# Reordered tail schedules of the Pool, Scalar, Vector and Tensor engines in the fused decoder layer, with the first tile-table step split in two

A Trainium2 kernel in raw Bass, reviewed for correctness before it was run.

## The reference

~~~python
import numpy as np
import jax
import jax.numpy as jnp
def _softmax(x, axis=-1):
    return jax.nn.softmax(x, axis=axis)
def _gelu(x):
    return jax.nn.gelu(x, approximate=True)
def _silu(x):
    return jax.nn.silu(x)
def _sigmoid(x):
    return jax.nn.sigmoid(x)
def _layernorm(x, axis=-1, eps=1e-05):
    m = jnp.mean(x, axis=axis, keepdims=True)
    v = jnp.var(x, axis=axis, keepdims=True)
    return (x - m) / jnp.sqrt(v + eps)
def _scatter_add(tgt, idx, src, axis=0):
    return tgt.at[idx].add(src)
def _segment_sum(src, seg, n):
    return jax.ops.segment_sum(src, seg, n)
kernel_name = 'mk_decoder_postln_d1_seqx_r4_be1f2b'
def setup_inputs(seed: int=0):
    np.random.seed(seed)
    _w = jnp.asarray
    def _rec_inputs():
        import jax
        import jax.numpy as jnp
        _rk = jax.random.key(seed)
        x = -0.0002928 + 1 * jax.random.normal(jax.random.fold_in(_rk, 1), (16, 128, 256), jnp.float32)
        _lenS = 128 - jax.random.randint(jax.random.fold_in(_rk, 7), (16,), 0, max(1, 128 // 4) + 1, jnp.int32)
        _lenS2 = 128 - jax.random.randint(jax.random.fold_in(_rk, 8), (16,), 0, max(1, 128 // 4) + 1, jnp.int32)
        _ctx_1024P = jax.random.normal(jax.random.fold_in(_rk, 11), (16, 16, 256), jnp.float32)
        _ctx_1024c = jax.random.dirichlet(jax.random.fold_in(_rk, 511), 0.3 * jnp.ones((16,), jnp.float32), (16, 128))
        _ctx_1024t = jnp.einsum('bsk,bkd->bsd', _ctx_1024c, _ctx_1024P)
        _ctx_1024t = _ctx_1024t * jax.lax.rsqrt(jnp.mean(jnp.square(_ctx_1024t)) + 1e-12) * 0.953939
        ctx_1024 = -1.39393e-06 + 0.999914 * (_ctx_1024t + 0.3 * jax.random.normal(jax.random.fold_in(_rk, 611), (16, 128, 256), jnp.float32))
        return (x, ctx_1024)
    x, ctx_1024 = _rec_inputs()
    def _L0_attn_setup():
        import jax, jax.numpy as jnp
        import numpy as np
        B, N, C, H = (4, 2048, 256, 16)
        D = C // H
        EPS = 1e-05
        key = jax.random.key(seed)
        ks = jax.random.split(key, 10)
        s = 1.0 / np.sqrt(C)
        return {'x': jax.random.normal(ks[0], (B, N, C), jnp.float32), 'Wq': jax.random.uniform(ks[1], (C, C), jnp.float32, -s, s), 'bq': jax.random.uniform(ks[2], (C,), jnp.float32, -s, s), 'Wk': jax.random.uniform(ks[3], (C, C), jnp.float32, -s, s), 'bk': jax.random.uniform(ks[4], (C,), jnp.float32, -s, s), 'Wv': jax.random.uniform(ks[5], (C, C), jnp.float32, -s, s), 'bv': jax.random.uniform(ks[6], (C,), jnp.float32, -s, s), 'Wo': jax.random.uniform(ks[7], (C, C), jnp.float32, -s, s), 'bo': jax.random.uniform(ks[8], (C,), jnp.float32, -s, s), 'ln_g': jnp.ones((C,), jnp.float32), 'ln_b': jnp.zeros((C,), jnp.float32)}
    _L0_attn_all = _L0_attn_setup()
    _L0_attn_in = {k: v for k, v in _L0_attn_all.items() if k in ('Wq', 'bq', 'Wk', 'bk', 'Wv', 'bv', 'Wo', 'bo', 'ln_g', 'ln_b')}
    del _L0_attn_all
    def _L0_xattn_setup():
        import jax, jax.numpy as jnp
        import numpy as np
        D_MODEL = 256
        N_HEADS = 16
        D_KEYS = D_MODEL // N_HEADS
        key = jax.random.key(seed)
        ks = jax.random.split(key, 11)
        B, L, S = (2, 512, 512)
        inp = {'queries': jax.random.normal(ks[0], (B, L, D_MODEL), dtype=jnp.float32), 'keys': jax.random.normal(ks[1], (B, S, D_MODEL), dtype=jnp.float32), 'values': jax.random.normal(ks[2], (B, S, D_MODEL), dtype=jnp.float32), 'Wq': jax.random.normal(ks[3], (D_MODEL, D_MODEL), dtype=jnp.float32) / np.sqrt(D_MODEL), 'bq': jax.random.normal(ks[4], (D_MODEL,), dtype=jnp.float32) / np.sqrt(D_MODEL), 'Wk': jax.random.normal(ks[5], (D_MODEL, D_MODEL), dtype=jnp.float32) / np.sqrt(D_MODEL), 'bk': jax.random.normal(ks[6], (D_MODEL,), dtype=jnp.float32) / np.sqrt(D_MODEL), 'Wv': jax.random.normal(ks[7], (D_MODEL, D_MODEL), dtype=jnp.float32) / np.sqrt(D_MODEL), 'bv': jax.random.normal(ks[8], (D_MODEL,), dtype=jnp.float32) / np.sqrt(D_MODEL), 'Wo': jax.random.normal(ks[9], (D_MODEL, D_MODEL), dtype=jnp.float32) / np.sqrt(D_MODEL), 'bo': jax.random.normal(ks[10], (D_MODEL,), dtype=jnp.float32) / np.sqrt(D_MODEL)}
        return inp
    _L0_xattn_all = _L0_xattn_setup()
    _L0_xattn_in = {k: v for k, v in _L0_xattn_all.items() if k in ('Wq', 'bq', 'Wk', 'bk', 'Wv', 'bv', 'Wo', 'bo')}
    del _L0_xattn_all
    def _L0_ffn_setup():
        import jax, jax.numpy as jnp
        import numpy as np
        B, S, D = (2, 256, 256)
        E, H, K, G = (8, 512, 2, 64)
        key = jax.random.key(seed)
        ks = jax.random.split(key, 5)
        return {'x': jax.random.normal(ks[0], (B, S, D), jnp.float32), 'wg1': jax.random.normal(ks[1], (D, G), jnp.float32) * 0.02, 'bg1': jnp.zeros((G,), jnp.float32), 'wg2': jax.random.normal(ks[2], (G, E), jnp.float32) * 0.02, 'w_in': jax.random.uniform(ks[3], (E, D, H), jnp.float32, -1.0 / D, 1.0 / D), 'w_out': jax.random.uniform(ks[4], (E, H, D), jnp.float32, -1.0 / H, 1.0 / H)}
    _L0_ffn_all = _L0_ffn_setup()
    _L0_ffn_in = {k: v for k, v in _L0_ffn_all.items() if k in ('wg1', 'bg1', 'wg2', 'w_in', 'w_out')}
    del _L0_ffn_all
    return {'x': x, 'ctx_1024': ctx_1024, 'L0_attn_Wq': _L0_attn_in['Wq'], 'L0_attn_bq': _L0_attn_in['bq'], 'L0_attn_Wk': _L0_attn_in['Wk'], 'L0_attn_bk': _L0_attn_in['bk'], 'L0_attn_Wv': _L0_attn_in['Wv'], 'L0_attn_bv': _L0_attn_in['bv'], 'L0_attn_Wo': _L0_attn_in['Wo'], 'L0_attn_bo': _L0_attn_in['bo'], 'L0_attn_ln_g': _L0_attn_in['ln_g'], 'L0_attn_ln_b': _L0_attn_in['ln_b'], 'L0_xattn_Wq': _L0_xattn_in['Wq'], 'L0_xattn_bq': _L0_xattn_in['bq'], 'L0_xattn_Wk': _L0_xattn_in['Wk'], 'L0_xattn_bk': _L0_xattn_in['bk'], 'L0_xattn_Wv': _L0_xattn_in['Wv'], 'L0_xattn_bv': _L0_xattn_in['bv'], 'L0_xattn_Wo': _L0_xattn_in['Wo'], 'L0_xattn_bo': _L0_xattn_in['bo'], 'L0_ffn_wg1': _L0_ffn_in['wg1'], 'L0_ffn_bg1': _L0_ffn_in['bg1'], 'L0_ffn_wg2': _L0_ffn_in['wg2'], 'L0_ffn_w_in': _L0_ffn_in['w_in'], 'L0_ffn_w_out': _L0_ffn_in['w_out']}
def reference(x, ctx_1024, L0_attn_Wq, L0_attn_bq, L0_attn_Wk, L0_attn_bk, L0_attn_Wv, L0_attn_bv, L0_attn_Wo, L0_attn_bo, L0_attn_ln_g, L0_attn_ln_b, L0_xattn_Wq, L0_xattn_bq, L0_xattn_Wk, L0_xattn_bk, L0_xattn_Wv, L0_xattn_bv, L0_xattn_Wo, L0_xattn_bo, L0_ffn_wg1, L0_ffn_bg1, L0_ffn_wg2, L0_ffn_w_in, L0_ffn_w_out):
    import jax
    import jax.numpy as jnp
    def _L0_attn_ref(x, Wq, bq, Wk, bk, Wv, bv, Wo, bo, ln_g, ln_b):
        import jax, jax.numpy as jnp
        import numpy as np
        B, N, C, H = (4, 2048, 256, 16)
        D = C // H
        EPS = 1e-05
        b, n, c = x.shape
        q = x @ Wq.T + bq
        k = x @ Wk.T + bk
        v = x @ Wv.T + bv
        split = lambda z: z.reshape(b, n, H, D).transpose(0, 2, 1, 3)
        q, k, v = (split(q), split(k), split(v))
        q = jax.nn.softmax(q, axis=-1)
        k = jax.nn.softmax(k, axis=-2)
        state = jnp.einsum('bhnd,bhne->bhde', k, v)
        out = jnp.einsum('bhnd,bhde->bhne', q, state)
        out = out.transpose(0, 2, 1, 3).reshape(b, n, c)
        mu = out.mean(-1, keepdims=True)
        var = out.var(-1, keepdims=True)
        out = (out - mu) * jax.lax.rsqrt(var + EPS) * ln_g + ln_b
        return out @ Wo.T + bo
    def _L0_xattn_ref(queries, keys, values, Wq, bq, Wk, bk, Wv, bv, Wo, bo):
        import jax, jax.numpy as jnp
        import numpy as np
        D_MODEL = 256
        N_HEADS = 16
        D_KEYS = D_MODEL // N_HEADS
        B, L, _ = queries.shape
        S = keys.shape[1]
        H, E = (N_HEADS, D_KEYS)
        scale = E ** (-0.5)
        q = (queries @ Wq.T + bq).reshape(B, L, H, E)
        k = (keys @ Wk.T + bk).reshape(B, S, H, E)
        v = (values @ Wv.T + bv).reshape(B, S, H, E)
        scores = jnp.einsum('blhe,bshe->bhls', q, k)
        attn = jax.nn.softmax(scores * scale, axis=-1)
        out = jnp.einsum('bhls,bshe->blhe', attn, v).reshape(B, L, H * E)
        return out @ Wo.T + bo
    def _L0_ffn_ref(x, wg1, bg1, wg2, w_in, w_out):
        import jax, jax.numpy as jnp
        import numpy as np
        B, S, D = (2, 256, 256)
        E, H, K, G = (8, 512, 2, 64)
        b, s, d = x.shape
        xt = x.reshape(-1, d)
        n = xt.shape[0]
        g = jax.nn.gelu(xt @ wg1 + bg1, approximate=False)
        logits = g @ wg2
        probs = jax.nn.softmax(logits, axis=-1)
        top_vals, top_idx = jax.lax.top_k(probs, K)
        gates = jnp.zeros_like(probs).at[jnp.arange(n)[:, None], top_idx].set(top_vals)
        h = jax.nn.gelu(jnp.einsum('nd,edh->enh', xt, w_in), approximate=False)
        o = jnp.einsum('enh,ehd->end', h, w_out)
        y = jnp.einsum('ne,end->nd', gates, o)
        return y.reshape(b, s, d)
    x = _layernorm(x + _L0_attn_ref(x, L0_attn_Wq, L0_attn_bq, L0_attn_Wk, L0_attn_bk, L0_attn_Wv, L0_attn_bv, L0_attn_Wo, L0_attn_bo, L0_attn_ln_g, L0_attn_ln_b), axis=-1)
    x = _layernorm(x + _L0_xattn_ref(x, ctx_1024, ctx_1024, L0_xattn_Wq, L0_xattn_bq, L0_xattn_Wk, L0_xattn_bk, L0_xattn_Wv, L0_xattn_bv, L0_xattn_Wo, L0_xattn_bo), axis=-1)
    x = _layernorm(x + _L0_ffn_ref(x, L0_ffn_wg1, L0_ffn_bg1, L0_ffn_wg2, L0_ffn_w_in, L0_ffn_w_out), axis=-1)
    return x
_drawn_inputs = setup_inputs
def setup_inputs(seed=0):
    import zlib
    import numpy as np
    out = dict(_drawn_inputs(seed))
    spreads = {'L0_attn_ln_g': (1.0, 0.2), 'L0_attn_ln_b': (0.0, 0.1), 'L0_ffn_bg1': (0.0, 2.0)}
    factors = {'L0_attn_bq': 8.0,
     'L0_attn_bk': 64.0,
     'L0_xattn_bq': 4.539,
     'L0_xattn_bk': 64.0,
     'L0_ffn_wg1': 26.192,
     'L0_ffn_wg2': 8.0,
     'L0_ffn_w_in': 8.0,
     'L0_ffn_w_out': 8.0}
    for name, (base, spread) in spreads.items():
        noise = np.random.default_rng([zlib.crc32(name.encode()), seed]).standard_normal(out[name].shape)
        drawn = base * np.exp(spread * noise) if base else spread * noise
        out[name] = jnp.asarray(drawn.astype(out[name].dtype))
    for name, factor in factors.items():
        out[name] = (out[name] * factor).astype(out[name].dtype)
    return out
~~~

## The kernel before

This version passed the check below.

Parts that the change does not touch are left out, as marked.

~~~python
from contextlib import ExitStack
import numpy as np
import concourse.bass as bass
from concourse import mybir
f32 = mybir.dt.float32
f16 = mybir.dt.float16
bf16 = mybir.dt.bfloat16
ACT = mybir.ActivationFunctionType
ALU = mybir.AluOpType
AX = mybir.AxisListType
NB, S, D = 16, 128, 256
NH, DH = 16, 16
NE, HID, G = 8, 512, 64
P = 128
KC = D // P
HC = HID // P
WSCALE = 256.0
PSCALE = 64.0
EPS = 1e-5
GT = 2
EARLY = 10
EDGE = (0, EARLY, 14, NB)
NG = len(EDGE) - 1
HALVES = 2
TW = HALVES * P
UNITS = (2 * NB * S + NE * (P - 1)) // P
SMALL = NE + (UNITS - NE) % 2
BIG = (UNITS - SMALL) // HALVES
MAXT = BIG + SMALL
FULL = -(-(2 * S * EARLY - NE * (TW - 1)) // TW)
MID = -(-(2 * S * NB - NE * (TW - 1)) // TW)
NX = 7
AHEAD = MAXT - BIG
CAP = NB * S + TW
RW = D + 6
RB, RG, RI = D, D + 2, D + 4
SPARE = MAXT * TW
# ... lines 38 to 42 left out
def decoder_layer(nc, x, ctx, wpack, rows, vecs, wg1, bg1, wg2, w_in, w_out, out):
    bkt = nc.dram_tensor("bkt", (NE * CAP + TW, RW), f32).ap()
    parts = nc.dram_tensor("parts", (SPARE + 2 * NB * S, D), f32).ap()
    es = ExitStack()
    with es:
        def sb(name, shape, dt=f32):
            return es.enter_context(nc.sbuf_tensor(name, shape, dt))
        def pair(name, shape, dt=f32):
            return [sb(f"{name}{i}", shape, dt) for i in range(2)]
        def sem(name):
            return es.enter_context(nc.semaphore(name))
# ... lines 54 to 71 left out
        XC = pair("XC", [P, 2 * KC, P])
        XCTh = pair("XCTh", [P, 2 * KC, P], f16)
        XCTl = pair("XCTl", [P, 2 * KC, P], f16)
        XB = pair("XB", [P, D])
        QV = pair("QV", [P, 2 * D])
        qmax = pair("qmax", [P, NH])
        QS = pair("QS", [P, D])
        QE = pair("QE", [P, D])
# ... lines 80 to 83 left out
        KE = pair("KE", [P, KC, P])
        ksum = pair("ksum", [P, KC])
        krec = pair("krec", [P, KC])
        QKT = pair("QKT", [P, 2 * KC, P])
        ST = pair("ST", [P, KC, P])
        OT = pair("OT", [P, KC, P])
# ... lines 90 to 93 left out
        R = pair("R", [P, 2, D])
# ... lines 95 to 99 left out
        QM = pair("QM", [P, KC, 2, P])
        QMb = [t[:].bitcast(bf16)[:, :, :, 1:2 * P:2] for t in QM]
        K2b = [t[:].bitcast(bf16)[:, :, 1:2 * P:2] for t in K2]
        NM = pair("NM", [P, 4, 32], bf16)
        MT = pair("MT", [P, P], bf16)
        EW = sb("EW", [P, NE, 2, 2048], f16)
        LS = pair("LS", [P, KC, P])
        RS = pair("RS", [P, KC, P])
        NT = pair("NT", [P, 2, KC, P])
        O2T = [t[:, 0, :, :] for t in NT]
        REC = sb("REC", [P, NB, RW])
        X2T = pair("X2T", [P, KC, P])
        rows_all = sb("rows_all", [P, NB, D])
        EX = [rows_all[:, 8 * p:8 * p + 8, :].rearrange("q b d -> q (b d)")
              .rearrange("q (u j t) -> q u j t", u=4, j=4) for p in range(2)]
        TX = [rows_all[:].rearrange("p b d -> p (b d)")[:, HALVES * RW * k:HALVES * RW * (k + 1)]
              .rearrange("p (f w) -> p f w", f=HALVES) for k in range(NX)]
        XR = [scratch[:, EARLY * P + D * k:EARLY * P + D * (k + 1)] for k in range(3)] + [sb("XR3", [P, D])[:]]
# ... lines 118 to 122 left out
        GG = scratch[:, 0:EARLY // 2 * P].rearrange("g (m t) -> g m t", t=P)
        L = sb("L", [P, NB, NE])
        LE = sb("LE", [P, NB, NE])
# ... lines 126 to 130 left out
        LG = sb("LG", [P, EARLY, NE])
        PLC = sb("PLC", [P, EARLY + 1, NE])
# ... lines 133 to 178 left out
        PT = [EW[:, 2 * k:2 * k + 2, :, :].rearrange("q e l n -> q (e l n)").bitcast(f32)
              .rearrange("q (b d) -> q b d", b=NB) for k in range(2)]
        EWF = [scratch[:, 2048 + 1024 * p:3072 + 1024 * p] for p in range(2)]
        TXh = [t[:].bitcast(f16).rearrange("p (c t) -> p c t", c=KC) for t in (QS[0], QS[1])]
        TXl = [t[:].bitcast(f16).rearrange("p (c t) -> p c t", c=KC) for t in (XB[0], XB[1])]
        HF = [scratch[:, 1024 * k:1024 * k + 1024].rearrange("p (h t) -> p h t", h=HC) for k in range(2)]
        HH = [t[:].bitcast(f16).rearrange("p (h t) -> p h t", h=HC) for t in QV]
        HL = [t[:].rearrange("p k d -> p (k d)").bitcast(f16).rearrange("p (h t) -> p h t", h=HC) for t in R]
        Y = [t[:].rearrange("p c t -> p (c t)").rearrange("p (f d) -> p f d", f=HALVES) for t in QKT]
# ... lines 188 to 192 left out
        bank = [es.enter_context(nc.psum_tensor(f"bank{i}", [P, 512], f32)) for i in range(8)]
# ... lines 194 to 245 left out
        NAT_BANK, SC_BANK = (0, 7, 6, 5), (2, 1, 4, 3)
        LGP = [bank[(7, 5, 5)[g]][:, 0:(EDGE[g + 1] - EDGE[g]) * NE] for g in range(NG)]
        PLP = [bank[(6, 4, 4)[g]][:, 256:256 + (EDGE[g + 1] - EDGE[g] + 1) * NE] for g in range(NG)]
# ... lines 249 to 360 left out
        def _(pool):
# ... lines 362 to 412 left out
            def scatter(n):
# ... lines 414 to 416 left out
                pool.nop(nofuse=True)
                pool.indirect_dma_start(bkt, bass.IndirectOffsetOnAxis(ap=dest[:, k, b:b + 1], axis=0), REC[:, b, :], None)\
                    .then_inc(s_scat[group(b)], 16)
            def emit(step, b, p, half):
# ... lines 421 to 445 left out
                if step == "n1":
# ... lines 447 to 449 left out
                    norm(1, p, b, R1[p], X1[p][:], s_x1)
                if step == "x1b":
                    pool.wait_ge(s_bo2_fold, 1)
                    if past(b, 4):
# ... lines 454 to 457 left out
                    pool.tensor_tensor(XR[b % 4], X1[p][:], rowb[:, RO2:RO2 + D], ALU.add)\
                        .then_inc(s_x1b, 1)
                if step == "nr":
                    pool.wait_ge(s_cstb, 6)
                    pool.wait_ge(s_nt, b + 1)
                    pool.tensor_scalar(NT[p][:, 1, :, :], NT[p][:, 1, :, :], -1.0, 2.0, ALU.mult, ALU.add).then_inc(s_two, 1)
                    pool.wait_ge(s_two, b + 1)
                    pool.tensor_tensor(O2T[p], O2T[p], NT[p][:, 1, :, :], ALU.mult).then_inc(s_o2T, 1)
                if step in ("pw1", "pw2"):
                    power(int(step[-1]), p, b)
                if step == "n2":
                    norm(2, p, b, R2[p], REC[:, b, 0:D], s_x2)
                if step == "sc":
                    scatter(b)
                if step == "past_ex":
                    pool.wait_ge(s_ex, 4 * b + 4)
                if step == "past_sc":
                    pool.wait_ge(s_sc, 4 * b + 4)
                if step == "past_nat":
                    pool.wait_ge(s_nat, 4 * b + 4)
                if step == "past_pv":
                    pool.wait_ge(s_pv, 4 * b + 4)
                if step == "past_mT":
                    pool.wait_ge(s_mT, b + 1)
            pipeline("qs:0 xb:0 qn:0 qs:1 xb:1 qn:1 pw0:0 n1:0 qs:2 xb:2 x1b:0",
                     "pw0/2 qn/1 n1/2 xb/0 x1b/2 n2/5 nr/4 qs/0", emit,
                     "pw0:13 qn:14 n1:13 xb:15 x1b:13 n2:10 nr:11 qs:15 "
                     "pw0:14 qn:15 n1:14 x1b:14 n2:11 nr:12 pw0:15 "
                     "pw1:15 sc:0 sc:1 x1b:15 sc:2 sc:3 past_mT:14 pw2:12 sc:4 sc:5 past_sc:14 sc:6 sc:7 past_nat:15 sc:8 sc:9 past_ex:14 sc:10 "
                     "pw2:13 sc:11 sc:12 past_mT:15 sc:13 sc:14 past_sc:15 sc:15 sc:16 past_ex:15 pw2:14 sc:17 past_pv:15 sc:18 sc:19 pw2:15 "
                     "sc:20 sc:21 sc:22 sc:23 sc:24 sc:25 sc:26 sc:27 sc:28 sc:29 sc:30 sc:31")
            def put(t):
                pool.wait_ge(s_home, t + 1)
                for f in range(halves(t)):
                    pool.wait_ge(s_y, upto(t) + f + 1)
                    pool.nop(nofuse=True)
                    pool.indirect_dma_start(parts, bass.IndirectOffsetOnAxis(ap=home[:, t, f:f + 1], axis=0),
                                            Y[t % 2][:, f, :], None).then_inc(s_put[t % 2][f], 16)
            for t in range(MAXT):
                put(t)
            def sum_of_choices(g):
                rows = slice(GT * g, GT * g + GT)
                pool.wait_ge(s_yld[g], 32)
                pool.tensor_tensor(rows_all[:, rows, :], PT[0][:, rows, :], PT[1][:, rows, :], ALU.add).then_inc(s_fadd, 1)
            for g in range(NB // GT):
                rows = slice(GT * g, GT * g + GT)
                if g % 2 == 0:
                    sum_of_choices(g + 1)
                pool.wait_ge(s_fve, g + 1)
                pool.tensor_tensor(frs[:, rows], fve[:, rows], neghalf[:, 0:GT], ALU.pow).then_inc(s_frs, 1)
        @block.scalar
        def _(act):
# ... lines 510 to 530 left out
            def emit(step, b, p, half):
# ... lines 532 to 600 left out
                if step[:-1] == "ex":
# ... lines 602 to 605 left out
                    act.activation(EX[p][:, u, :, :], chunks(bank[SC_BANK[u]], 4), ACT.Exp, scale=DH ** -0.5)\
                       .then_inc(s_ex, 1)
                if step == "lns":
                    act.wait_ge(s_pv, 4 * b + 4)
                    act.activation(LS[p][:], bank[B_PV][:, D:2 * D].rearrange("p (c t) -> p c t", c=KC), ACT.Ln).then_inc(s_ln, 1)
                if step == "rec":
                    act.wait_ge(s_ln, b + 1)
                    if past(b, 2):
                        act.wait_ge(s_nt, b - 1)
                    act.activation(RS[p][:], LS[p][:], ACT.Exp, scale=-1.0).then_inc(s_rec, 1)
                if step == "gelu":
                    gate_hidden(EDGE[b], EDGE[b + 1])
                if step == "back":
                    act.preload_act_table_set("natural_log_exp_and_others")
                if step == "exps":
                    act.wait_ge(s_off, b + 1)
                    rows = slice(EDGE[b], EDGE[b + 1])
                    act.activation(LE[:, rows, :], L[:, rows, :], ACT.Exp).then_inc(s_le, 1)
                if step == "second":
                    act.wait_ge(s_gap, b + 1)
                    rows = slice(EDGE[b], EDGE[b + 1])
                    act.activation(second[:, rows], gap[:, rows], ACT.Exp).then_inc(s_second, 1)
                if step == "lcp":
                    act.wait_ge(s_l_ps, 1)
                    copy(LG[:].rearrange("p b e -> p (b e)"), LGP[0], s_lcp)
                if step == "pcp":
                    act.wait_ge(s_cnt_ps, 1)
                    copy(PLC[:].rearrange("p b e -> p (b e)"), PLP[0], s_pcp)
                if step == "high":
                    tile_high(b)
                if step == "X2T":
                    act.wait_ge(s_x2T, b + 1)
                    if past(b, 2):
                        act.wait_ge(s_gh, b // 2)
                    copy(X2T[p][:], chunks(bank[B_X2], KC), s_x2sb)
                if step == "gcp" and b % 2:
                    act.wait_ge(s_gh, half + 1)
                    if b >= EARLY:
                        act.wait_ge(s_l_ps, 1)
                    copy(GG[:, half % (EARLY // 2), :], bank[B_GH][:, 0:P], s_gcp)
                if step == "ewh" and b >= 1:
                    e, q = (b - 1) // 2, (b - 1) % 2
                    act.wait_ge(s_ewld[q], 16 * (e + 1))
                    act.activation(EW_v[:, e, 0, q, :], EWF[q], ACT.Copy, scale=WSCALE).then_inc(s_ewh, 1)
            pipeline("XCTh:0 wh:1 XCTh:1 wh:2 qe:0 ke:0 gw:0 qkT:0 qe:1 ke:1 OT:0 K2:0 V2:0 XCTh:2 qkT:1 X1T:0 qe:2 ke:2 OT:1 QM0:0 ewh:1",
                     "ex0/4 ex1/4 ex2/4 ex3/4 XCTh/0 qkT/1 X2T/6 K2/2 X1T/2 MTc/3 V2/2 lns/4 rec/4 ewh/1 "
                          "gcp/6 OT/1 qe/0 ke/0 QM0/2", emit,
                     "ex0:11 ex1:11 ex2:11 ex3:11 XCTh:15 qkT:14 X2T:9 K2:13 X1T:13 MTc:12 V2:13 lns:11 rec:11 ewh:14 gcp:9 OT:14 "
                     "qe:15 ke:15 QM0:13 gelu:0 back:0 lcp:0 "
                     "ex0:12 ex1:12 ex2:12 ex3:12 exps:0 qkT:15 X2T:10 K2:14 X1T:14 MTc:13 V2:14 second:0 lns:12 rec:12 OT:15 "
                     "pcp:0 QM0:14 ewh:15 "
                     "ex0:13 ex1:13 ex2:13 ex3:13 K2:15 X2T:11 lns:13 rec:13 gcp:11 X1T:15 MTc:14 V2:15 ewh:16 QM0:15 "
                     "ex0:14 ex1:14 ex2:14 ex3:14 MTc:15 lns:14 rec:14 ex0:15 X2T:12 ex1:15 ex2:15 ex3:15 "
                     "lns:15 rec:15 X2T:13 gcp:13 gelu:1 X2T:14 exps:1 X2T:15 second:1 gcp:15 gelu:2 high:0 "
                     "exps:2 second:2 high:1")
            act.preload_act_table(ACT.Gelu)
            def hidden(t):
                act.wait_ge(s_up, t + 1)
                if t >= 2:
                    act.wait_ge(s_hl, upto(t - 1))
                    act.wait_ge(s_dn, t - 1)
                n = halves(t)
                hc = HC // n
                for g in range(n):
                    for dst, signal in ((HF, s_hf), (HH, s_hh)):
                        act.activation(dst[t % 2][:, hc * g:hc * g + hc, 0:n * P], chunks(bank[2 * (t % 2) + g], hc, n * P),
                                       ACT.Gelu, scale=2.0 / WSCALE).then_inc(signal, 1)
            hidden(0)
            for t in range(MAXT):
                if t == FULL - 1:
                    tile_high(FULL)
                if t + 2 < MAXT and t + 2 != FULL:
                    tile_high(t + 2)
                if t + 1 < MAXT:
                    hidden(t + 1)
# ... lines 681 to 693 left out
        def _(dve):
# ... lines 695 to 771 left out
            def second_gate(g):
                rows = groups[g]
                dve.wait_ge(s_second, g + 1)
                dve.tensor_tensor(REC[:, rows, RG + 1], second[:, rows], REC[:, rows, RG], ALU.mult).then_inc(s_rec_ok, 1)
            def destinations(g):
                rows = groups[g]
# ... lines 778 to 787 left out
                small(dve.tensor_reduce(dest_f[:, :, rows], spick[:, :, rows, :], AX.X, ALU.add))
                dve.tensor_copy(dest[:, :, rows], dest_f[:, :, rows]).then_inc(s_dest, 1)
                if g == NG - 1:
                    small(dve.tensor_copy(total[:], place[:, n, :]))
# ... lines 792 to 801 left out
            def tables_experts(lo, hi, n, hit):
# ... lines 803 to 807 left out
                small(dve.tensor_scalar(texp[:, lo:hi], texp_f[:, lo:hi], float(NE - 1), None, ALU.min))
            def tables(lo, hi, part=None):
                n = hi - lo
                hit = passed[:, lo:hi, :] if lo else passed0[:]
                rows = halves(lo) * P
                if part != 1:
                    tables_experts(lo, hi, n, hit)
                if part == 0:
                    return
                small(dve.scalar_tensor_tensor(origin[:, 0:NE], start[:], -float(rows), ecap[:], ALU.mult, ALU.add))
                if lo:
                    small(dve.scalar_tensor_tensor(origin[:, 0:NE], used[:], float(TW), origin[:, 0:NE], ALU.mult, ALU.add))
                small(dve.tensor_tensor(hit, along[:, 0:NE + 1].unsqueeze(1).to_broadcast([P, n, NE + 1]),
                                        texp_f[:, lo:hi].unsqueeze(2).to_broadcast([P, n, NE + 1]), ALU.is_equal))
                small(dve.tensor_tensor(hit, hit,
                                        origin[:].unsqueeze(1).to_broadcast([P, n, NE + 1]), ALU.mult))
                small(dve.tensor_reduce(base_f[:, lo:hi], hit, AX.X, ALU.add))
                small(dve.scalar_tensor_tensor(base_f[:, lo:hi], along[:, lo:hi], float(rows), base_f[:, lo:hi],
                                               ALU.mult, ALU.add))
                dve.tensor_scalar(base[:, lo:hi], base_f[:, lo:hi], float(NE * CAP), None, ALU.min).then_inc(s_tables, 1)
            def full_tiles(part):
                if part == 0:
                    over_steps(PLC[:, EARLY, :], 1, ALU.is_ge)
                    starts(0)
                    return
                if part == 1:
                    tables(0, FULL)
                    return
                small(dve.tensor_scalar(room[:], start[:], -1.0, float(FULL), ALU.mult, ALU.add))
                small(dve.tensor_scalar(room[:], room[:], 0.0, None, ALU.max))
                small(dve.tensor_tensor(used[:], room[:], ntile[:], ALU.min))
            def whole_tiles(part):
                if part == 0:
                    over_steps(total[:], 1, ALU.is_ge)
                    small(dve.tensor_tensor(ntile[:], ntile[:], used[:], ALU.subtract))
                    starts(FULL)
                if part == 1:
                    tables(FULL, MID, 0)
                if part == 2:
                    tables(FULL, MID, 1)
            def big_tiles(part):
                if part == 0:
                    small(dve.tensor_scalar(room[:], start[:], -1.0, float(MID), ALU.mult, ALU.add))
                    small(dve.tensor_scalar(room[:], room[:], 0.0, None, ALU.max))
                    small(dve.tensor_tensor(room[:], room[:], ntile[:], ALU.min))
                    small(dve.tensor_tensor(used[:], used[:], room[:], ALU.add))
                    over_steps(total[:], 0, ALU.is_gt)
                if part == 1:
                    small(dve.tensor_copy(odd[:], ntile[:]))
                    small(dve.tensor_scalar(total[:], total[:], float(P), None, ALU.subtract))
                    over_steps(total[:], 0, ALU.is_gt)
                    small(dve.tensor_tensor(odd[:], odd[:], ntile[:], ALU.add))
                    small(dve.tensor_tensor(ntile[:], ntile[:], used[:], ALU.subtract))
                if part == 2:
                    starts(MID)
                    small(dve.tensor_scalar(start[:], start[:], float(BIG), None, ALU.min))
                    small(dve.tensor_scalar(room[:], start[:], -1.0, float(BIG), ALU.mult, ALU.add))
                    small(dve.tensor_tensor(ntile[:], ntile[:], room[:], ALU.min))
                    small(dve.tensor_tensor(big[:], used[:], ntile[:], ALU.add))
                if part == 3:
                    tables(MID, BIG, 0)
                if part == 4:
                    tables(MID, BIG, 1)
            def small_tiles(part):
                if part == 0:
                    small(dve.tensor_copy(used[:], big[:]))
                    small(dve.scalar_tensor_tensor(ntile[:], big[:], -2.0, odd[:], ALU.mult, ALU.add))
                    starts(BIG)
                if part == 1:
                    tables(BIG, MAXT, 0)
                if part == 2:
                    tables(BIG, MAXT, 1)
            def tables_of_round(t):
                if t < 5:
# ... lines 882 to 884 left out
            def tile_low(t):
# ... lines 886 to 889 left out
                dve.tensor_tensor(TXl[t % 2][:, :, 0:n], chunks(bank[7 - t % 2], KC, n), TXh[t % 2][:, :, 0:n], ALU.subtract)\
                   .then_inc(s_tTl, 1)
            def whose(t):
                n = halves(t)
                rows = TX[t % NX][:, 0:n, :]
# ... lines 895 to 899 left out
            def emit(step, b, p, half):
# ... lines 901 to 985 left out
                if step[:-1] == "mx":
# ... lines 987 to 990 left out
                    dve.tensor_reduce(NM[p][:, u, 0:4], chunks(bank[NAT_BANK[u]], 4), AX.X, ALU.max,
                                      negate=True).then_inc(s_mx, 1)
                if step == "O2T":
                    dve.wait_ge(s_rec, b + 1)
                    if past(b, 2):
                        dve.wait_ge(s_ao2, b - 1)
                    dve.tensor_tensor(NT[p][:].rearrange("p h c t -> p h (c t)"),
                                      bank[B_PV][:, :].rearrange("p (h n) -> p h n", h=2),
                                      RS[p][:].rearrange("p c t -> p (c t)").unsqueeze(1).to_broadcast([P, 2, D]),
                                      ALU.mult).then_inc(s_nt, 1)
                if step == "R2":
                    dve.wait_ge(s_ao2, b + 1)
                    dve.wait_ge(s_x1b, b + 1)
                    if past(b, 2):
                        dve.wait_ge(s_x2, b - 1)
                    dve.tensor_tensor(R2[p], bank[B_AO2][:, 0:D], XR[b % 4], ALU.add).then_inc(s_r2, 1)
                if step == "ewl" and b >= 1:
                    e, q = (b - 1) // 2, (b - 1) % 2
                    dve.wait_ge(s_ewh, b)
                    dve.scalar_tensor_tensor(EW_v[:, e, 1, q, :], EWF[q], WSCALE, EW_v[:, e, 0, q, :],
                                             ALU.mult, ALU.subtract).then_inc(s_ewl, 1)
                if step == "s2":
                    dve.wait_ge(s_r2, b + 1)
                    stats(2, p, b, R2[p])
                if step == "nr":
                    dve.wait_ge(s_nt, b + 1)
                    dve.tensor_scalar(NT[p][:, 1, :, :], NT[p][:, 1, :, :], -1.0, 2.0, ALU.mult, ALU.add).then_inc(s_two, 1)
                    dve.wait_ge(s_two, b + 1)
                    dve.tensor_tensor(O2T[p], O2T[p], NT[p][:, 1, :, :], ALU.mult).then_inc(s_o2T, 1)
                if step == "n1":
                    dve.wait_ge(s_rs[1], b + 1)
# ... lines 1022 to 1024 left out
                    dve.tensor_scalar(X1[p][:], R1[p], mv[1][p][:, 0:1], rstd[1][p][:], ALU.subtract, ALU.mult).then_inc(s_x1, 1)
                if step == "n2":
                    dve.wait_ge(s_rs[2], b + 1)
                    dve.wait_ge(s_x2, b)
                    dve.tensor_scalar(REC[:, b, 0:D], R2[p], mv[2][p][:, 0:1], rstd[2][p][:], ALU.subtract, ALU.mult).then_inc(s_x2, 1)
                if step in ("choice1", "choice2"):
                    choice(b, int(step[-1]) - 1)
                if step == "gate1":
                    first_gate(b)
                if step == "gate2":
                    second_gate(b)
                if step == "dest":
                    destinations(b)
                if step == "full":
                    full_tiles(b)
                if step == "low":
                    tile_low(b)
                if step == "whose":
                    whose(b)
            pipeline("XCTl:0 wl:1 consts:0 qvsb:0 qmax:0 kmax:0 bofold:0 XCTl:1 wl:2 qsum:0 krec:0 qvsb:1 qmax:1 kmax:1 womid:0 masks:0 STm:0 qsum:1 krec:1 s0:0 R1:0 s1:0 XCTl:2 STm:1 qvsb:2 qmax:2 kmax:2 qsum:2 krec:2 s0:1 R1:1 s1:1 QM1:0",
                     "mx0/3 mx1/3 mx2/3 mx3/3 XCTl/0 R2/5 s2/5 ewl/2 STm/1 O2T/4 qvsb/0 qmax/0 s0/1 kmax/0 "
                          "QM1/2 R1/1 qsum/0 s1/1 krec/0", emit,
                     "mx0:12 mx1:12 mx2:12 mx3:12 XCTl:15 R2:10 s2:10 ewl:13 STm:14 O2T:11 qvsb:15 qmax:15 s0:14 kmax:15 QM1:13 R1:14 "
                     "qsum:15 s1:14 krec:15 "
                     "mx0:13 mx1:13 mx2:13 mx3:13 choice1:0 choice2:0 R2:11 s2:11 ewl:14 STm:15 O2T:12 gate1:0 s0:15 dest:0 gate2:0 "
                     "QM1:14 R1:15 s1:15 "
                     "mx0:14 n1:15 mx1:14 mx2:14 mx3:14 R2:12 s2:12 O2T:13 nr:13 QM1:15 full:0 n2:12 mx0:15 mx1:15 mx2:15 "
                     "mx3:15 R2:13 s2:13 O2T:14 nr:14 n2:13 full:1 full:2 ewl:15 ewl:16 R2:14 s2:14 O2T:15 nr:15 R2:15 s2:15 n2:14 "
                     "choice1:1 n2:15 choice2:1 gate1:1 dest:1 gate2:1 low:0 "
                     "choice1:2 choice2:2 gate1:2 dest:2 gate2:2 whose:0 low:1 whose:1")
            def hidden_low(t):
                n = halves(t)
                hc = HC // n
                for g in range(n):
                    part = slice(hc * g, hc * g + hc)
                    dve.wait_ge(s_hf, upto(t) + g + 1)
                    dve.wait_ge(s_hh, upto(t) + g + 1)
                    if t >= 2:
                        dve.wait_ge(s_dn, t - 1)
                    dve.tensor_tensor(HL[t % 2][:, part, 0:n * P], HF[t % 2][:, part, 0:n * P], HH[t % 2][:, part, 0:n * P],
                                      ALU.subtract).then_inc(s_hl, 1)
            def gated(t):
                dve.wait_ge(s_dn, t + 1)
                for f in range(halves(t)):
                    if t >= 2:
                        dve.wait_ge(s_put[t % 2][f], 16 * (t // 2))
                    dve.scalar_tensor_tensor(Y[t % 2][:, f, :], bank[4 + t % 2][:, f * D:(f + 1) * D],
                                             gate[:, t, 0, f:f + 1], TX[t % NX][:, f, 0:D],
                                             ALU.mult, ALU.add).then_inc(s_y, 1)
            hidden_low(0)
            whole_tiles(0)
            for t in range(MAXT):
                if t == FULL - 1:
                    tile_low(FULL)
                    whose(FULL)
                    gated(t)
                    tile_low(FULL + 1)
                    whose(FULL + 1)
                    hidden_low(FULL)
                    tables_of_round(t)
                    continue
                if t + 2 < MAXT and t + 2 != FULL:
                    tile_low(t + 2)
                if t == 0:
# ... lines 1089 to 1091 left out
                if t == 0:
                    whole_tiles(2)
                if t + 2 < MAXT and t + 2 != FULL:
                    whose(t + 2)
                gated(t)
                tables_of_round(t)
# ... lines 1098 to 1120 left out
        def _(pe):
# ... lines 1122 to 1129 left out
            def token_major(dst, col, width, th, tl):
                return split3(pe, dst, lambda c: th[:, c, :], lambda c: tl[:, c, :],
                              w(wh, col, width), w(wl, col, width))
            def full(dst, a, b):
                for c in range(KC):
                    last = pe.matmul(dst, a(c), b(c), start=(c == 0), stop=(c == KC - 1))
                return last
            def turn(dst, src, n):
                for c in range(n):
                    last = pe.transpose(dst[:, c * P:(c + 1) * P], src(c), ident[:])
                return last
            def through(signal, each, part, at):
                if isinstance(at, int):
                    at = min(at, NB - 1)
                    if at < 0:
                        return
                pe.wait_ge(signal, each * at + part)
            def gated_through(at):
                pairs = (min(at, NB - 1) + 1) // 2
# ... lines 1149 to 1187 left out
            def expert_of(t):
                if t in (FULL, MID):
                    pe.wait_ge(s_tables, 2 + (FULL, MID).index(t))
                if t >= BIG:
                    pe.wait_ge(s_tables, 4)
# ... lines 1193 to 1228 left out
            def emit(step, b, p, half):
                counted = isinstance(b, int)
                first = counted and b == 0
                if step == "xcT":
# ... lines 1233 to 1237 left out
                    if counted:
                        through(s_bs[0], 1, 1, b - 2)
                        through(s_xcTl, 1, 1, b - 1)
                    turn(bank[B_XC], lambda c: XC[p][:, c, :], 2 * KC).then_inc(s_xcT, 1)
                if step == "qv":
                    if first:
# ... lines 1244 to 1273 left out
                if step == "mean":
                    pe.wait_ge(s_wo_fold, KC)
                    pe.wait_ge(s_bo_fold, 1)
                    full(bank[B_AO][:, D:2 * D], lambda c: mean[:], lambda c: wf[:, c, FO:FO + D]).then_inc(s_mean_ps, 1)
                if step == "kv2":
                    if first:
# ... lines 1280 to 1287 left out
                if step == "qk":
# ... lines 1289 to 1296 left out
                    turn(bank[B_QK], lambda c: QE[p][:, c * P:(c + 1) * P], KC)
                    turn(bank[B_QK][:, D:2 * D], lambda c: KE[p][:, c, :], KC).then_inc(s_qk_ps, 1)
                if step == "st":
                    pe.wait_ge(s_qkT, b + 1)
# ... lines 1301 to 1322 left out
                if step == "ao":
# ... lines 1324 to 1329 left out
                    if counted:
                        through(s_mx, 4, 3, b - 2)
                        through(s_r1, 1, 1, b - 1)
                    full(bank[B_AO][:, 0:D], lambda c: OT[p][:, c, :], lambda c: wf[:, c, FO:FO + D]).then_inc(s_ao_ps, 1)
                if step == "x1T":
                    pe.wait_ge(s_x1, b + 1)
                    through(s_ex, 4, 4, b - 2)
                    if counted:
                        through(s_oT, 1, 1, b)
                        through(s_x1sb, 1, 1, b - 1)
                    turn(bank[B_X1], lambda c: X1[p][:, c * P:(c + 1) * P], KC).then_inc(s_x1T, 1)
                if step == "q2":
                    pe.wait_ge(s_x1sb, b + 1)
# ... lines 1343 to 1350 left out
                    for f in range(KC):
                        last = full(bank[(B_Q2, B_Q2B)[f]][:, 0:P], lambda c: wf[:, c, FQ2 + f * P:FQ2 + (f + 1) * P],
                                    lambda c: X1T[p][:, c, :])
                    last.then_inc(s_q2_ps, 1)
                if step == "nat":
                    pe.wait_ge(s_k2, 2 * b + 2)
                    pe.wait_ge(s_qm0, 2 * b + 2)
# ... lines 1358 to 1368 left out
                    for j in range(4):
                        for u in range(4):
                            last = pe.matmul(bank[NAT_BANK[u]][:, j * P:(j + 1) * P], QMb[p][rows32(u), j // 2, j % 2, :],
                                             K2b[p][rows32(u), j // 2, :], start=True, stop=True)
                            if j == 3:
                                last.then_inc(s_nat, 1)
                if step == "mT":
                    if first:
                        pe.wait_ge(s_cstb, 2)
# ... lines 1378 to 1382 left out
                    pe.transpose(bank[B_MT][:, 0:P // 2].bitcast(bf16), NM[p][:].rearrange("p s m -> p (s m)"),
                                 identb[:]).then_inc(s_mT_ps, 1)
                if step == "sc":
                    if first:
                        pe.wait_ge(s_cstb, 10)
# ... lines 1388 to 1402 left out
                    for c in range(KC):
                        for u in range(4):
# ... lines 1405 to 1407 left out
                            if c == KC - 1:
                                last.then_inc(s_sc, 1)
                if step == "pv":
                    pe.wait_ge(s_v2, b + 1)
                    pe.wait_ge(s_ex, 4 * b + 4)
# ... lines 1413 to 1423 left out
                    for q in range(2):
                        for u in range(4):
                            last = pe.matmul(bank[B_PV][rows32(u), D:2 * D], onesq[:, q, :], EX[p][:, u, q:4:2, :],
                                             start=(q == 0), stop=(q == 1))
                            if q == 1:
                                last.then_inc(s_pv, 1)
                if step == "ao2":
                    pe.wait_ge(s_o2T, b + 1)
                    through(s_ex, 4, 2, b + 1)
                    if counted:
                        through(s_r2, 1, 1, b - 1)
                        through(s_st, 2, 2, b + 3)
                    full(bank[B_AO2][:, 0:D], lambda c: O2T[p][:, c, :], lambda c: wf[:, c, FO2:FO2 + D]).then_inc(s_ao2, 1)
                if step == "x2T":
                    pe.wait_ge(s_x2, b + 1)
                    through(s_qkT, 1, 1, b + 5)
                    if counted:
# ... lines 1441 to 1443 left out
                        through(s_x2sb, 1, 1, b - 1)
                    turn(bank[B_X2], lambda c: REC[:, b, c * P:(c + 1) * P], KC).then_inc(s_x2T, 1)
                if step == "gh" and b % 2:
                    if b == 1:
                        pe.wait_ge(s_g_ld, 80)
# ... lines 1449 to 1452 left out
                    for c in range(KC):
                        for q in range(2):
                            last = pe.matmul(bank[B_GH][G * q:G * q + G, 0:P], wg1_f[:, c, :], X2T[q][:, c, :],
                                             start=(c == 0), stop=(c == KC - 1))
                    last.then_inc(s_gh, 1)
                if step == "lg":
                    if b == 0:
                        pe.wait_ge(s_mx, 4 * 13 + 2)
# ... lines 1461 to 1463 left out
                    gate_logits(EDGE[b], EDGE[b + 1], True)
                if step == "cnt":
                    if b == 0:
                        pe.wait_ge(s_gcp, EARLY // 2)
                    counts(b)
                if step == "turn":
                    tile_turn(b)
                if step == "upa":
                    pe.wait_ge(s_tables, 1)
                    pe.wait_ge(s_ewl, 2 * NE)
                    held[b] = expert_of(b)
                    up(b, held[b], range(0, HC // 2))
                if step == "upb":
                    up(b, held[b], range(HC // 2, HC))
                if step == "cntpre":
                    counts_of_earlier(b)
            pipeline("xcT:0 qv:0 kk:0 xcT:1 bo:0 bo2:0 qv:1 kk:1 qk:0 mean:0 kv2:0 st:0 oT:0 ao:0 xcT:2 qk:1 st:1 qv:2 kk:2 x1T:0 oT:1 ao:1 q2:0 kv2:1 nat:0",
                     "xcT/0 qk/1 ao2/5 x1T/2 x2T/6 pv/4 mT/3 st/1 qv/0 gh/6 oT/1 kk/0 q2/2 ao/1 sc/3 nat/2 "
                         "kv2/1", emit,
                     "xcT:15 qk:14 ao2:10 x1T:13 x2T:9 pv:11 mT:12 st:14 qv:15 gh:9 oT:14 kk:15 q2:13 ao:14 sc:12 nat:13 qk:15 lg:0 kv2:14 "
                     "ao2:11 x1T:14 x2T:10 pv:12 mT:13 st:15 oT:15 cnt:0 q2:14 ao:15 sc:13 nat:14 kv2:15 "
                     "x2T:11 ao2:12 pv:13 gh:11 mT:14 x1T:15 q2:15 sc:14 nat:15 ao2:13 pv:14 mT:15 sc:15 x2T:12 ao2:14 pv:15 "
                     "x2T:13 cntpre:1 gh:13 ao2:15 x2T:14 lg:1 x2T:15 gh:15 turn:0 cnt:1 cntpre:2 lg:2 upa:0 cnt:2 turn:1 upb:0")
            e, e_next = held[0], expert_of(1)
            for t in range(MAXT):
                if t == FULL - 1:
                    tile_turn(FULL)
                    e_next = expert_of(FULL)
                    e_after = down(t, e)
                    tile_turn(FULL + 1)
                    up(FULL, e_next)
                    e, e_next = e_next, e_after
                    continue
                if t + 2 < MAXT and t + 2 != FULL:
                    tile_turn(t + 2)
                if t + 1 < MAXT:
                    up(t + 1, e_next)
                e, e_next = e_next, down(t, e)
def kernel(**inputs):
    import concourse.bacc as bacc
    from concourse.bass_utils import run_bass_kernel_spmd
    a = {k: np.asarray(v) for k, v in inputs.items()}
    def chunked(m):
        return m.reshape(-1, P, m.shape[-1]).transpose(1, 0, 2)
# ... lines 1508 to 1526 left out
    args = [nc.dram_tensor(k, v.shape, mybir.dt.from_np(v.dtype), kind="ExternalInput").ap()
            for k, v in arrays.items()]
    out = nc.dram_tensor("out", (NB, S, D), f32, kind="ExternalOutput").ap()
# ... lines 1530 to 1533 left out
~~~

## The change

The change shortens the drain of the 16-batch attention pipeline and the hand-over to the expert tiles. It re-sequences the tail step strings so that work on batches 13 to 15, gate logits, counts and the first expert tile overlap better. The first tile-table computation is split into an expert half and a base half, so each can fill a separate gap on the Vector engine. One pacing wait on Pool is dropped because a later wait covers it.

~~~diff
--- before.py
+++ after.py
@@ -482,10 +482,10 @@
             pipeline("qs:0 xb:0 qn:0 qs:1 xb:1 qn:1 pw0:0 n1:0 qs:2 xb:2 x1b:0",
                      "pw0/2 qn/1 n1/2 xb/0 x1b/2 n2/5 nr/4 qs/0", emit,
                      "pw0:13 qn:14 n1:13 xb:15 x1b:13 n2:10 nr:11 qs:15 "
                      "pw0:14 qn:15 n1:14 x1b:14 n2:11 nr:12 pw0:15 "
-                     "pw1:15 sc:0 sc:1 x1b:15 sc:2 sc:3 past_mT:14 pw2:12 sc:4 sc:5 past_sc:14 sc:6 sc:7 past_nat:15 sc:8 sc:9 past_ex:14 sc:10 "
-                     "pw2:13 sc:11 sc:12 past_mT:15 sc:13 sc:14 past_sc:15 sc:15 sc:16 past_ex:15 pw2:14 sc:17 past_pv:15 sc:18 sc:19 pw2:15 "
+                     "pw1:15 sc:0 sc:1 x1b:15 sc:2 sc:3 past_mT:14 pw2:12 sc:4 sc:5 past_sc:14 sc:6 sc:7 past_nat:15 sc:8 pw2:13 sc:9 past_ex:14 sc:10 "
+                     "sc:11 past_mT:15 sc:12 sc:13 past_sc:15 sc:14 sc:15 pw2:14 sc:16 sc:17 past_pv:15 sc:18 pw2:15 sc:19 "
                      "sc:20 sc:21 sc:22 sc:23 sc:24 sc:25 sc:26 sc:27 sc:28 sc:29 sc:30 sc:31")
             def put(t):
                 pool.wait_ge(s_home, t + 1)
                 for f in range(halves(t)):
@@ -655,9 +655,9 @@
                      "ex0:12 ex1:12 ex2:12 ex3:12 exps:0 qkT:15 X2T:10 K2:14 X1T:14 MTc:13 V2:14 second:0 lns:12 rec:12 OT:15 "
                      "pcp:0 QM0:14 ewh:15 "
                      "ex0:13 ex1:13 ex2:13 ex3:13 K2:15 X2T:11 lns:13 rec:13 gcp:11 X1T:15 MTc:14 V2:15 ewh:16 QM0:15 "
                      "ex0:14 ex1:14 ex2:14 ex3:14 MTc:15 lns:14 rec:14 ex0:15 X2T:12 ex1:15 ex2:15 ex3:15 "
-                     "lns:15 rec:15 X2T:13 gcp:13 gelu:1 X2T:14 exps:1 X2T:15 second:1 gcp:15 gelu:2 high:0 "
+                     "X2T:13 lns:15 rec:15 gcp:13 gelu:1 X2T:14 exps:1 X2T:15 second:1 gcp:15 gelu:2 high:0 "
                      "exps:2 second:2 high:1")
             act.preload_act_table(ACT.Gelu)
             def hidden(t):
                 act.wait_ge(s_up, t + 1)
@@ -829,10 +829,10 @@
                 if part == 0:
                     over_steps(PLC[:, EARLY, :], 1, ALU.is_ge)
                     starts(0)
                     return
-                if part == 1:
-                    tables(0, FULL)
+                if part in (1, 2):
+                    tables(0, FULL, part - 1)
                     return
                 small(dve.tensor_scalar(room[:], start[:], -1.0, float(FULL), ALU.mult, ALU.add))
                 small(dve.tensor_scalar(room[:], room[:], 0.0, None, ALU.max))
                 small(dve.tensor_tensor(used[:], room[:], ntile[:], ALU.min))
@@ -1048,11 +1048,11 @@
                      "qsum:15 s1:14 krec:15 "
                      "mx0:13 mx1:13 mx2:13 mx3:13 choice1:0 choice2:0 R2:11 s2:11 ewl:14 STm:15 O2T:12 gate1:0 s0:15 dest:0 gate2:0 "
                      "QM1:14 R1:15 s1:15 "
                      "mx0:14 n1:15 mx1:14 mx2:14 mx3:14 R2:12 s2:12 O2T:13 nr:13 QM1:15 full:0 n2:12 mx0:15 mx1:15 mx2:15 "
-                     "mx3:15 R2:13 s2:13 O2T:14 nr:14 n2:13 full:1 full:2 ewl:15 ewl:16 R2:14 s2:14 O2T:15 nr:15 R2:15 s2:15 n2:14 "
-                     "choice1:1 n2:15 choice2:1 gate1:1 dest:1 gate2:1 low:0 "
-                     "choice1:2 choice2:2 gate1:2 dest:2 gate2:2 whose:0 low:1 whose:1")
+                     "mx3:15 R2:13 s2:13 ewl:15 O2T:14 nr:14 n2:13 ewl:16 R2:14 s2:14 O2T:15 nr:15 full:1 R2:15 s2:15 n2:14 "
+                     "choice1:1 n2:15 choice2:1 full:2 gate1:1 dest:1 gate2:1 full:3 "
+                     "choice1:2 low:0 choice2:2 whose:0 gate1:2 dest:2 gate2:2 low:1 whose:1")
             def hidden_low(t):
                 n = halves(t)
                 hc = HC // n
                 for g in range(n):
@@ -1481,10 +1481,10 @@
                      "xcT/0 qk/1 ao2/5 x1T/2 x2T/6 pv/4 mT/3 st/1 qv/0 gh/6 oT/1 kk/0 q2/2 ao/1 sc/3 nat/2 "
                          "kv2/1", emit,
                      "xcT:15 qk:14 ao2:10 x1T:13 x2T:9 pv:11 mT:12 st:14 qv:15 gh:9 oT:14 kk:15 q2:13 ao:14 sc:12 nat:13 qk:15 lg:0 kv2:14 "
                      "ao2:11 x1T:14 x2T:10 pv:12 mT:13 st:15 oT:15 cnt:0 q2:14 ao:15 sc:13 nat:14 kv2:15 "
-                     "x2T:11 ao2:12 pv:13 gh:11 mT:14 x1T:15 q2:15 sc:14 nat:15 ao2:13 pv:14 mT:15 sc:15 x2T:12 ao2:14 pv:15 "
-                     "x2T:13 cntpre:1 gh:13 ao2:15 x2T:14 lg:1 x2T:15 gh:15 turn:0 cnt:1 cntpre:2 lg:2 upa:0 cnt:2 turn:1 upb:0")
+                     "x2T:11 ao2:12 pv:13 gh:11 mT:14 x1T:15 q2:15 sc:14 nat:15 ao2:13 pv:14 mT:15 sc:15 x2T:12 ao2:14 x2T:13 cntpre:1 pv:15 "
+                     "gh:13 ao2:15 lg:1 x2T:14 x2T:15 gh:15 cnt:1 cntpre:2 lg:2 turn:0 upa:0 cnt:2 turn:1 upb:0")
             e, e_next = held[0], expert_of(1)
             for t in range(MAXT):
                 if t == FULL - 1:
                     tile_turn(FULL)
~~~

## The check

The check is the build for the chip, then a run in the instruction-level simulator with its race detector on. The run must end, and the outputs must be finite and agree with the reference within bounds. The ways it can end:

A. it passes
B. a data race: two accesses to the same memory (SBUF, PSUM or DRAM) that nothing orders, a PSUM bank conflict among them
C. a semaphore race: a wait that different increments can meet, or an increment or clear that is not ordered with a wait and can change what the wait sees
D. deadlock or hang: instructions wait on each other for ever, whether the build finds the cycle, the simulator stops, or the run times out
E. NaN or inf turns up in an output or on the way
F. wrong values: finite, but they differ from the reference by more than the check allows
G. a read of memory that was never written or still holds another tile's data, or an access out of bounds
H. the build refuses the kernel: no space, an operand or instruction that the hardware rules do not allow, or a check of the builder such as low-precision accumulation
I. the chip stops the program with an error

## The review, before the run

All ordering here is by explicit semaphores plus the in-order queue of each engine. Moving a step can therefore remove an order that an earlier neighbour supplied.

**Table split.** `tables(0, FULL, part - 1)` runs `tables_experts` for part 0 and the rest for part 1. Only part 1 ends in `.then_inc(s_tables, 1)`, so the count stays one per call. `hit` is rewritten by `is_equal` in part 1, so only `texp_f` must survive `choice1:1` and `choice2:1`. `full:3` still follows `starts(0)` and precedes `whole_tiles(0)`. Safe in the visible code; aliases of `passed0` and `start` are not shown.

**Pool.** `past_ex:15` is gone, but `past_pv:15` remains before `sc:18`, and `pv` waits `s_ex` at `4 * b + 4`. The last two group-0 scatters therefore still follow every read of `EX`. `pw2` keeps its order 12, 13, 14, 15. All 32 scatters remain.

**Cycles.**
- ACT now does `X2T:13` before `lns:15`. It needs PE `x2T:13`, which needs DVE `n2:13`.
- `n2:13` needs `O2T:14` (`rec:14`, earlier on ACT) and `pw2:13` (before `past_pv:15` on Pool). None needs `pv:15`.
- `ao2:14` needs `s_ex >= 62`, met by `ex1:15`, which precedes `X2T:13`.
- `lg:1` needs `gelu:1`, then `gcp:13`, then `gh:13`; all come earlier.
- `low:0` needs `turn:0` after `lg:2`. `lg:2` needs `gelu:2`, which is before `high:0`. `cnt:2` follows `upa:0`, and `choice2:2` follows `low:0`. No loop.

**Expert weights.** `ewl:15` and `ewl:16` wait for `s_ewh` 15 and 16. ACT supplies both before `ex0:14`. `s_ewl` still reaches 16 for `upa:0`.

**X2T reuse.** `X2T:14` and `X2T:15` both need `s_gh >= 7`; `gh:13` supplies it before `x2T:14`.

**PSUM bank 4, the least trusted place.** `SC_BANK = (2, 1, 4, 3)`, so the third score block of batch 15 is in all 512 columns of bank 4, and ACT reads it in `ex2:15`. `PLP[1]` is `bank[4][:, 256:296]`, and `cntpre:1` starts the group-1 counts there.

The old PE order was `pv:15 x2T:13 cntpre:1`. `pv:15` executes `pe.wait_ge(s_ex, 4 * b + 4)`, which is 64, so `ex2:15` had finished. The new order is `ao2:14 x2T:13 cntpre:1 pv:15`.

What PE now knows before `cntpre:1`:
- `ao2:14` gives `through(s_ex, 4, 2, 15)`, which is 62: only `ex0:15` and `ex1:15`. `ex2:15` makes 63.
- `x2T:13` waits `s_x2 >= 14` and `s_x2sb >= 13`. `X2T:12` sits before `ex1:15` on ACT.
- `n2:13` reaches back through DVE and Pool to `rec:14`, `past_nat:15` and `past_sc:14`, none of which includes `ex2:15`.

In the visible code nothing orders ACT's read of bank 4 before PE's write into it. The emit branch is only `counts_of_earlier(b)`, without the bank wait that `lg:0` (`s_mx, 4 * 13 + 2`) and `cnt:0` (`s_gcp`) carry. Those waits suggest that bank waits are added only where order does not already give them. In the old order `pv:15` gave this one. A wait on `s_ex` inside the hidden body would close the hole.

The Trainium skill's PSUM page says the chip does not arbitrate two engines in one bank and quadrant. An ACT read against a PE write is a collision. Even if `ex2:15` normally finishes during `ao2:14`, an order-based detector would report the pair.

**Accumulation.** `pv:15` now runs between `cntpre:1` and `cnt:1`. If it shared bank 4, its `start=True` would clear the accumulation bits of the counts. `B_PV` is not shown. The old placement of `cntpre:1` after `pv:15`, ahead of `gh:13`, suggests a different bank.

**Numerics.** No arithmetic, dtype or shape changes.

Chances: A 0.36, B 0.47, C 0.02, D 0.06, E 0.01, F 0.05, G 0.01, H 0.01, I 0.01.

Forecast: B

## The result

The version failed with a data race.

~~~text
PsumBankConflict: PSUM bank conflict (core 0): PE WRITE(bank4) and the earlier Activation READ(bank4) both use PSUM bank 4, partitions 0-31, and nothing orders them: the earlier instruction is Activation instruction #346 and engine PE is only synchronized with Activation instructions through #345. Two engines may not access one 2048-byte PSUM bank within the same 32-partition quadrant at the same time, reads included and whether or not their bytes overlap (here partitions 0-127 on Activation and 0-127 on PE): the bank is one single-ported RAM per partition and the hardware does not arbitrate. On trn2 the NEFF runs to completion and NRT reports TRAINIUM_NC_ERROR_TYPE_PSUM_COLLISION (NRT_EXEC_COMPLETED_WITH_ERR, code 1004), a colliding read can return corrupted data and a colliding Activation or DVE write is mostly dropped; measured for every pairing of a PE write, an Activation read or write and a DVE read or write in one block, clean across quadrants and across banks. Order the two with a semaphore wait, or put them on different banks. (neuron-cc's scheduler fences such pairs, in a pass concourse does not run; Tile serializes the accesses to each PSUM bank.)
Prior Instruction I-2557 : ACT Activation wait:S[s_pv]>=56 out=[dt.float32@rows_all_set+3072:[[4096, 128], [1, 512]]] in=[dt.float32@bank4_set:[[512, 128], [1, 512]], 0, 0.25, 0] func=ActivationFunctionType.Exp  update:S[s_ex]++1
Current Instruction I-8514 :  PE Matmult wait:S[s_dest]>=1 out=[dt.float32@bank4_set+256:[[512, 128], [1, 40]]] in=[dt.float16@selh_set:[[136, 128], [0, 5], [1, 8]], dt.float16@ones_set:[[128, 128], [1, 128]]] start_tensor_calc=True stop_tensor_calc=False tile_size=(128, 128) tile_position=(0, 0) 
~~~

## The repair

A later version passed the same check. Against the failing version:

~~~diff
--- before.py
+++ after.py
@@ -1476,20 +1476,20 @@
                 if step == "upb":
                     up(b, held[b], range(HC // 2, HC))
                 if step == "cntpre":
                     counts_of_earlier(b)
             pipeline("xcT:0 qv:0 kk:0 xcT:1 bo:0 bo2:0 qv:1 kk:1 qk:0 mean:0 kv2:0 st:0 oT:0 ao:0 xcT:2 qk:1 st:1 qv:2 kk:2 x1T:0 oT:1 ao:1 q2:0 kv2:1 nat:0",
                      "xcT/0 qk/1 ao2/5 x1T/2 x2T/6 pv/4 mT/3 st/1 qv/0 gh/6 oT/1 kk/0 q2/2 ao/1 sc/3 nat/2 "
                          "kv2/1", emit,
                      "xcT:15 qk:14 ao2:10 x1T:13 x2T:9 pv:11 mT:12 st:14 qv:15 gh:9 oT:14 kk:15 q2:13 ao:14 sc:12 nat:13 qk:15 lg:0 kv2:14 "
                      "ao2:11 x1T:14 x2T:10 pv:12 mT:13 st:15 oT:15 cnt:0 q2:14 ao:15 sc:13 nat:14 kv2:15 "
-                     "x2T:11 ao2:12 pv:13 gh:11 mT:14 x1T:15 q2:15 sc:14 nat:15 ao2:13 pv:14 mT:15 sc:15 x2T:12 ao2:14 x2T:13 cntpre:1 pv:15 "
-                     "gh:13 ao2:15 lg:1 x2T:14 x2T:15 gh:15 cnt:1 cntpre:2 lg:2 turn:0 upa:0 cnt:2 turn:1 upb:0")
+                     "x2T:11 ao2:12 pv:13 gh:11 mT:14 x1T:15 q2:15 sc:14 nat:15 ao2:13 pv:14 mT:15 sc:15 x2T:12 ao2:14 x2T:13 pv:15 "
+                     "cntpre:1 gh:13 ao2:15 lg:1 x2T:14 x2T:15 gh:15 cnt:1 cntpre:2 lg:2 turn:0 upa:0 cnt:2 turn:1 upb:0")
             e, e_next = held[0], expert_of(1)
             for t in range(MAXT):
                 if t == FULL - 1:
                     tile_turn(FULL)
                     e_next = expert_of(FULL)
                     e_after = down(t, e)
                     tile_turn(FULL + 1)
                     up(FULL, e_next)
                     e, e_next = e_next, e_after
~~~

## Why

**The two accesses.** The report pairs a PE matmul with an ACT `Exp` in bank 4.

The matmul writes `bank4_set+256`, 40 columns. That is `PLP[1]`: `PLP` puts group 1 on bank 4 from column 256, and `(EDGE[2] - EDGE[1] + 1) * NE` is (14 - 10 + 1) * 8 = 40. It starts an accumulation and waits for `s_dest` 1. In the PE tail the first step for group 1's counts is `cntpre:1`, which calls `counts_of_earlier(1)`.

The `Exp` reads all 512 columns of bank 4 and writes `rows_all_set+3072`. `EX[1]` starts at row 8 of `rows_all`, which is element 8 * 256 = 2048. Each `u` takes 512 elements, so 3072 is `p` = 1, `u` = 2, and `SC_BANK[2]` is 4. Its wait, `s_pv` at 56, is four increments for each of batches 0 to 13, and batch 13 is the previous user of `EX[1]`. The read is therefore `ex2:15`.

**The missing order.** PE knows of ACT's progress only through its waits. In the failing order `ao2:14 x2T:13 cntpre:1 pv:15`, the strongest visible ones before `cntpre:1` are these:

- `ao2:14` runs `through(s_ex, 4, 2, b + 1)`, which is 4 * 15 + 2 = 62.
- `x2T:13` waits for `s_x2sb` 13, the copy `X2T:12`, which precedes `ex1:15` on ACT.
- The matmul itself waits for `s_dest` 1, produced by `dest:0`, far earlier on DVE.

With four increments per batch in queue order, `ex1:15` makes 62 and `ex2:15` makes 63. PE is thus one ACT instruction short. This fits the report's "only synchronized with Activation instructions through #345" against instruction #346.

Before the change the order was `pv:15 x2T:13 cntpre:1`. `pv:15` contains `pe.wait_ge(s_ex, 4 * b + 4)`, which is 64. Because PE is in order, that wait also protected bank 4 for `cntpre:1`, although it stands there to protect `EX`. Moving `cntpre:1` ahead of `pv:15` removed the protection.

The columns overlap as well. If PE writes first, `ex2:15` reads counts where scores of batch 15 stood.

**The repair.** It changes only the PE string, to `x2T:13 pv:15` followed by `cntpre:1`. The wait for 64 again stands before the write, so all four score reads of batch 15 are complete. This is a cure: a real semaphore wait orders the two engines. It does not restore the old order entirely, since `x2T:13` still runs before `pv:15`.

The other edits play no part. The Pool string, ACT's earlier `X2T:13`, the split of `tables(0, FULL)`, the Vector string and the new places of `lg:1`, `x2T:14` and `turn:0` all stay in the version that passed.

A wait for `s_ex` at 63 in front of `cntpre:1` would order the pair while keeping it before `pv:15` (not run).

**Not settled.** The body of `counts_of_earlier` and some waits of `x2T` are not printed. The report shows only that none of them reaches past #345. It also does not show whether the two accesses overlapped in time in the simulator, only that nothing orders them.

## On a chip

Yes, it can do harm: the Trainium skill's PSUM page says a TensorE write against a ScalarE read in one bank and quadrant at the same time is not arbitrated, ends with status 1004 and can return wrong data to the reader, and the tool message says the same. By the code the columns also overlap, so a PE write that lands first would replace scores of batch 15 before `Exp` reads them. Whether the timing of a given chip run brings the two together is not run.

## The review in hindsight

The review was right, in both letter and place. The deciding step was to list what PE already knows before `cntpre:1` and turn it into a number: `through(s_ex, 4, 2, 15)` is 62, while "`ex2:15` makes 63". It paired this with the reason the old order was safe, the wait for 64 inside `pv:15`. It also followed `x2T:13` back through DVE and Pool to see whether another path reached `ex2:15`, and found none.

The open point about this race was the hidden body of `counts_of_earlier`, which the review said could close the hole with a wait on `s_ex`. The report shows the matmul waiting on `s_dest` instead. The doubt about `pv:15` clearing the counts' accumulation bits did not come into play, since the run stopped earlier and the repair puts `pv:15` first. One slip does not bear on the fault: "only `texp_f` must survive" is too narrow, since part 1 of `tables(0, FULL)` also reads `start` and `ecap`.

## What to carry to other kernels

When steps of an in-order engine are re-sequenced, a wait inside the step that moves away may also have protected the steps behind it. For each step that now runs earlier, list the highest semaphore value the engine has already waited for and compare it with the value set by each other engine's last access before it to the same PSUM bank. Count to the single instruction: here 62 against 63 was the whole fault. Count reads too, because a PE write and an ACT read in one bank and quadrant conflict.
